# A change to a kernel

A Trainium2 kernel in raw Bass. Each change is traced through the code before it is run; then its result is given, and at the end why.

## The inputs

From the reference program:

~~~python
kernel_name = 'mk_adaln_ffn_d2_seqx_r8_b864f3'
~~~

The reference program's inputs, by name, type and shape:

~~~text
x: float32 [32, 128, 128]
cond_1024: float32 [32, 128]
L0_cond_W_z: float32 [128, 128]
L0_cond_U_z: float32 [128, 128]
L0_cond_C_z: float32 [128, 128]
L0_cond_b_z: float32 [128]
L0_cond_W_r: float32 [128, 128]
L0_cond_U_r: float32 [128, 128]
L0_cond_C_r: float32 [128, 128]
L0_cond_b_r: float32 [128]
L0_cond_W: float32 [128, 128]
L0_cond_U: float32 [128, 128]
L0_cond_C: float32 [128, 128]
L0_cond_b: float32 [128]
L0_ffn_rW: float32 [128, 8]
L0_ffn_rb: float32 [8]
L0_ffn_W1: float32 [8, 128, 512]
L0_ffn_b1: float32 [8, 512]
L0_ffn_W2: float32 [8, 512, 128]
L0_ffn_b2: float32 [8, 128]
L0_ffn_sW1: float32 [2, 128, 512]
L0_ffn_sb1: float32 [2, 512]
L0_ffn_sW2: float32 [2, 512, 128]
L0_ffn_sb2: float32 [2, 128]
L1_cond_Wq1: float32 [128, 128]
L1_cond_bq1: float32 [128]
L1_cond_Wq2: float32 [128, 128]
L1_cond_bq2: float32 [128]
L1_cond_Wk1: float32 [128, 128]
L1_cond_bk1: float32 [128]
L1_cond_Wk2: float32 [128, 128]
L1_cond_bk2: float32 [128]
L1_cond_Wv: float32 [256, 128]
L1_cond_bv: float32 [128]
L1_cond_alpha: float32 []
L1_ffn_wg: float32 [128, 8]
L1_ffn_fc1_w: float32 [8, 512, 128]
L1_ffn_fc1_b: float32 [8, 512]
L1_ffn_fc2_w: float32 [8, 512, 128]
L1_ffn_fc2_b: float32 [8, 128]
L1_ffn_ln_gamma: float32 [128]
L1_ffn_ln_beta: float32 [128]
~~~

## The kernel

This version passes the check below. Parts that the changes do not touch are left out, as marked.

~~~python
from contextlib import ExitStack
import numpy as np
import concourse.bass as bass
from concourse import mybir
F32 = mybir.dt.float32
F32R = mybir.dt.float32r
U32 = mybir.dt.uint32
ALU = mybir.AluOpType
ACT = mybir.ActivationFunctionType
AX = mybir.AxisListType
P = 128
B, T = 32, 128
N = B * T
H = 512
HB = H // P
# ... lines 16 to 18 left out
TOPK = 2
STEPS = 8
CH = STEPS * B
NCH = N // CH
CT = CH // P
# ... lines 24 to 35 left out
    if isinstance(value, int) and value <= 0:
        return
    eng.wait_ge(sem, value)
MOE_ROWS = E * N
RW = P + 2
def tile_jobs():
    out, sure = [], 0
    for c in range(NCH):
        while sure < TOPK * (c + 1) - (E - 1):
            out.append(("d", sure, c))
            sure += 1
    for e in range(E):
        if e:
            out.append(("d", sure + e - 1, NCH - 1))
        out.append(("s", e, NCH - 1))
    return out
JOBS = tile_jobs()
NJ = len(JOBS)
DYN_JOBS = [j for j in range(NJ) if JOBS[j][0] == "d"]
ND = len(DYN_JOBS)
SURE = TOPK * NCH - (E - 1)
NJ_SURE = SURE
# ... lines 58 to 81 stand in the diff
    return dict(gates=1, scores=2, second=2, masks=3, share=4, tanh=3, rows=2, rows_out=3, count=4, places=(5, 6))
class Slots:
    def __init__(self):
        self.scan, self.first, self.chunk_half = {}, {}, {}
        self.units, self.first_slot = [], []
        s = 0
        for c in range(NCH):
            for hf in range(2 * STEPS):
                self.scan[s] = (c * STEPS + hf // 2, hf % 2)
                self.chunk_half[s] = (c, hf)
                if 2 * STEPS * c + hf in HALVES:
                    self.place(s, HALVES[2 * STEPS * c + hf])
                s += 1
        for k, u in enumerate(AFTER):
            self.chunk_half[s] = (NCH, k)
            self.place(s, u)
            s += 1
        self.second = {}
        nxt, at = 0, 0
        while nxt < len(self.units):
            if self.first_slot[nxt] + BEHIND <= at:
                self.second[at] = nxt
                nxt += 1
            at += 1
        self.n = at + 8
        second_slot = {u: t for t, u in self.second.items()}
        self.sums, self.sum_of = [], {}
        for u, (kind, a, q) in enumerate(self.units):
            if q == 0:
                self.sums.append((kind, a))
            self.sum_of[u] = len(self.sums) - 1
        self.sum_ends = {second_slot[u] + 1: u for u in range(len(self.units)) if self.is_last(u)}
        self.cols, self.back = {}, {}
# ... lines 115 to 121 stand in the diff
            at = self.slot_of(c + 1, 0)
            self.split[at], self.split[at + 1] = (c, 0), (c, 1)
        self.send = {}
        for at, j in self.back.items():
            self.send[at + 2] = j
        self.pick = {}
        for t, j in enumerate(DYN_JOBS):
            c = JOBS[j][2]
            k = t - min(v for v in range(ND) if JOBS[DYN_JOBS[v]][2] == c)
            at = self.slot_of(c + 1, 10 if c + 1 < NCH else 8) + 3 * k
            for part in range(3):
                self.pick[at + part] = (t, part)
    def place(self, s, u):
        self.first[s] = len(self.units)
        self.units.append(u)
        self.first_slot.append(s)
    def slot_of(self, c, hf):
        return next(s for s, x in self.chunk_half.items() if x == (c, hf))
    def is_last(self, u):
        kind, a, q = self.units[u]
        return q == NSH * HB - 1 if kind == "s" else q % HB == HB - 1
    def is_first(self, u):
        kind, a, q = self.units[u]
# ... lines 145 to 150 stand in the diff
def act_has_room(s):
    return s < PLAN.slot_of(NCH, 0)
def w1_turns():
    out = []
    for s in range(PLAN.n):
        if s in PLAN.cols:
            out.append(("t", PLAN.cols[s]))
        if s in PLAN.first:
            out.append(("u", PLAN.first[s]))
    return out
W1_TURNS = w1_turns()
W1_TURN = {x: v for v, x in enumerate(W1_TURNS)}
def events(s):
    return PLAN.chunk_half.get(s, (None, None))
def sessions():
    out = [("x", 0), ("cond", 0)]
    for s in range(PLAN.n):
        c, hf = events(s)
        if c is not None:
            if c == 0 and hf == 2:
                out.append(("vec", 0))
            if c >= 1 and hf == times(c)["gates"]:
                out.append(("gates", c - 1))
            if c >= 1 and hf == times(c)["rows"]:
                out.append(("rows", c - 1))
            if c >= 1 and hf == times(c)["count"]:
                out.append(("rank", c - 1))
            if c < NCH - 1 and hf == 9:
                out.append(("x", c + 1))
    return out
SESSIONS = sessions()
BEFORE = {x: SESSIONS[i - 1] for i, x in enumerate(SESSIONS) if i}
# ... lines 183 to 190 left out
RANK_STEPS, PICK_STEPS, NUMBER_STEPS, LAST_STEPS = 4, 6, 5, 6
def build(nc, d, out):
    with ExitStack() as ctx:
        def sb(name, shape, dt=F32):
            return ctx.enter_context(nc.sbuf_tensor(name, shape, dt))
        def sem(name):
            return ctx.enter_context(nc.semaphore(name))
        bank = [ctx.enter_context(nc.psum_tensor(f"bank{i}", [P, 512], F32)) for i in range(8)]
# ... lines 199 to 243 left out
def load_expert_weights(sp, d, raw, wts_in, e):
    q = e % 2
    sp.dma_start(raw[q][:, 0:H].rearrange("p (m n) -> p m n", m=HB), d["L1_ffn_fc1_w"][e].rearrange("(m p) n -> p m n", p=P)).then_inc(wts_in[q], 16)
    sp.dma_start(raw[q][:, H:2 * H].rearrange("p (m n) -> p m n", m=HB), d["L1_ffn_fc2_w"][e].rearrange("(m p) n -> p m n", p=P)).then_inc(wts_in[q], 16)
# ... lines 248 to 251 left out
def phase_scan(nc, d, m):
    bank, ident, identr, vecs, vecT = m["bank"], m["ident"], m["identr"], m["vecs"], m["vecT"]
# ... lines 254 to 258 left out
    with ExitStack() as ctx:
        def sb(name, shape, dt=F32):
            return ctx.enter_context(nc.sbuf_tensor(name, shape, dt))
        def sem(name):
            m["scan_sems"].append(nc.alloc_semaphore(name=name))
# ... lines 264 to 274 left out
        h = [h_own[c % 2] for c in range(NCH)] + [h_own[1]]
# ... lines 276 to 301 left out
        pos_all = sb("pos_all", [P, NCH * CT * 2], U32)
# ... lines 303 to 322 left out
        tag_to = sb("tag_to", [P, NJ * CT], U32)
        tag_share = sb("tag_share", [P, NJ * CT])
        dw = [sb(f"dw{i}", [P, SW], F32R)[:] for i in range(DW - 1)] + [m["g_all"][:, 6 * H:10 * H]]
        db = [sb(f"db{i}", [P, HB + 1]) for i in range(DW)]
        bias5 = sb("bias5", [P, E * (HB + 1)])
# ... lines 328 to 336 left out
        at = XR * CT * RW
        yT = [wide[:, at + i * CH:at + (i + 1) * CH] for i in range(2)]
        at += 2 * CH
        yrow = [wide[:, at + i * CH:at + (i + 1) * CH] for i in range(YR)]
        at += YR * CH
        yg = [[a[:, 0:GRP * P] for a in hs]] + [[wide[:, at + (2 * i + q) * GRP * P:at + (2 * i + q + 1) * GRP * P] for q in range(TOPK)] for i in range(YG - 1)]
# ... lines 343 to 351 left out
        r_acc = sem("r_acc"); r_tanh = sem("r_tanh"); z_acc = sem("z_acc"); z_tanh = sem("z_tanh"); rh_ready = sem("rh_ready")
        kept_ready = sem("kept_ready"); hh_acc = sem("hh_acc"); hh_tanh = sem("hh_tanh"); zhh_ready = sem("zhh_ready")
        h_ready = sem("h_ready"); h_split = sem("h_split")
        h1_done = sem("h1_done0"); hidden_done = sem("hidden_done"); hi_ready = sem("hi_ready"); lo_done = sem("lo_done0")
        l2_done = sem("l2_done"); y_read = sem("y_read")
        cols_acc = sem("cols_acc"); cols_ready = sem("cols_ready"); yT_ready = sem("yT_ready0"); back_acc = sem("back_acc"); yrow_ready = sem("yrow_ready")
        rows_in = [sem(f"moe_rows_in{i}") for i in range(XR)]; dw_in = [sem(f"dw_in{i}") for i in range(DW)]; db_in = [sem(f"db_in{i}") for i in range(DW)]
        y_sent = [sem(f"y_sent{i}") for i in range(YR)]; tags_ready = sem("tags_ready")
        yg_in = [sem(f"yg_in{i}") for i in range(YG)]; added = sem("added"); mix_acc = sem("mix_acc"); mixed = sem("mixed")
        gate_acc = sem("gate_acc"); gate_step = sem("gate_step"); gate_tanh = sem("gate_tanh"); lg_ready = sem("lg_ready")
        hrow_acc = sem("hrow_acc"); hrow_ready = sem("hrow_ready"); rank_acc = sem("rank_acc0"); rank_step = sem("rank_step"); rank_seen = sem("rank_seen")
        place_ready = sem("place_ready"); number_step = sem("number_step"); pick_step = sem("pick_step"); rem_ready = sem("rem_ready")
        last_step = sem("last_step"); clamped = sem("clamped"); skip_ready = sem("skip_ready"); beyond_ready = sem("beyond_ready")
        sent_h = [sem(f"sent_h{i}") for i in range(2)]
        bias5_ready = sem("bias5_ready"); run_zero = sem("run_zero0")
        small_bank = bank[7]
        xt_cols = small_bank[:, CH:2 * CH]
        xT_bt = xT[:].rearrange("p (t b) -> p b t", b=B)
        y_src = moe_out.rearrange("(q g b p) c -> q g p b c", q=TOPK, b=GRP, p=P)
        def half(a, k):
            return a[:, k * CH:(k + 1) * CH]
# ... lines 373 to 379 stand in the diff
            return half(g_hi[u % 3], u // 3 % 2)
        def glo(u):
            return half(g_lo[u % 3], u // 3 % 2)
        def loaded(e):
            if e < 4:
                return wide[:, e * 2 * H:(e + 1) * 2 * H]
            return x1T[:, (e - 4) * 2 * H:(e - 3) * 2 * H] if e < 8 else xT[:, 8 * CH + (e - 8) * 2 * H:8 * CH + (e - 7) * 2 * H]
        def w_part(e, k):
            return w_all[:, e * SW + k * H:e * SW + (k + 1) * H]
        def v3(a, w):
            return a[:].rearrange("p (k e) -> p k e", e=w)
        def columns_of(c):
            return h_hi[c % 2], h_lo[c % 2]
        def last_unit(kind, c):
            return max(u for u in range(NU0) if PLAN.units[u][0] == kind and PLAN.units[u][1] == c)
        def weights_of(u, layer):
            kind, a, q = PLAN.units[u]
            hb, k = q % HB, 2 * layer - 2
            if is_dynamic(u):
                b_ = dw[DYN_JOBS.index(a) % DW]
                hi, lo = b_[:, k * H:(k + 1) * H], b_[:, (k + 1) * H:(k + 2) * H]
            else:
                e = q // HB if kind == "s" else NSH + JOBS[a][1]
                hi, lo = w_part(e, k), w_part(e, k + 1)
            return hi[:, hb * P:(hb + 1) * P], lo[:, hb * P:(hb + 1) * P]
        def h1_bias(u):
# ... lines 406 to 410 left out
            return vecT[:, R_B1 + HB * JOBS[a][1] + q:R_B1 + HB * JOBS[a][1] + q + 1]
        def is_dynamic(u):
            kind, a, q = PLAN.units[u]
            return kind == "m" and JOBS[a][0] == "d"
# ... lines 415 to 430 left out
        with nc.Block() as block:
            @block.sync
            def _(sp):
                def load_x(n):
                    for k in range(CT):
                        sp.dma_start(xrows[:, k * P:(k + 1) * P],
                                     d["x"][:, n * STEPS + k * STEPS // CT:n * STEPS + (k + 1) * STEPS // CT, :].rearrange("b t c -> t b c")).then_inc(x_in, 16)
# ... lines 438 to 458 left out
                for e in range(NE0):
                    a, b_ = (d["L0_ffn_sW1"][e], d["L0_ffn_sW2"][e]) if e < NSH else (d["L0_ffn_W1"][e - NSH], d["L0_ffn_W2"][e - NSH])
                    sp.dma_start(loaded(e)[:, 0:H], a).then_inc(w_in[e], 16)
                    sp.dma_start(loaded(e)[:, H:2 * H].rearrange("p (m n) -> p m n", m=HB), b_.rearrange("(m p) n -> p m n", p=P)).then_inc(w_in[e], 16)
                    if e == 1:
                        sp.wait_ge(xt_acc, 1)
                        load_x(1)
                fill()
                def next_x(n):
                    sp.wait_ge(xt_acc, n)
                    load_x(n)
                def spare_slots(part):
                    sp.wait_ge(zt_ready, 2)
                    for e in (2 * part, 2 * part + 1):
                        sp.dma_start(slots[(2 * e + 1) * CAP:(2 * e + 2) * CAP, :].rearrange("(p k n) c -> p k (n c)", p=P, n=2),
                                     zt.unsqueeze(1).broadcast_to([P, ST // 2, 2 * ROWW])).then_inc(zeroed, 16)
                    rows = TOPK * N // E
                    for e in (2 * part, 2 * part + 1):
                        sp.dma_start(results[e * rows:(e + 1) * rows, :].rearrange("(p n) c -> p n c", p=P),
                                     zt[:, 0:P].unsqueeze(1).broadcast_to([P, rows // P, P])).then_inc(zeroed, 16)
                def tile_in(j):
                    kind, i, c = JOBS[j]
                    if j == 0 or JOBS[j - 1][2] != c:
                        for k in range(2):
                            sp.wait_ge(sent_h[k], 16 * TOPK * CT * sum(b % 2 == k for b in range(c + 1)))
                    if j >= XR:
# ... lines 485 to 491 stand in the diff
                        row = sp.value_load(tile_er[0:1, 2 * i + 1:2 * i + 2], min_val=0, max_val=MOE_ROWS - CH)
                    sp.dma_start(xr[j % XR], moe_rows[bass.ds(row, CH), :].rearrange("(n p) c -> p n c", p=P)).then_inc(rows_in[j % XR], 16)
                def tile_weights(j):
                    kind, t, c = JOBS[j]
                    if kind == "d":
# ... lines 497 to 502 stand in the diff
                def attention_weights():
                    for dst, src in ((raw[0][:, 0:P], d["L1_cond_Wq2"]), (raw[0][:, P:2 * P], d["L1_cond_Wk2"]),
                                     (raw[0][:, 2 * P:3 * P], d["L1_cond_Wv"][P:2 * P, :]), (m["wv1"][:], d["L1_cond_Wv"][0:P, :]),
                                     (m["bvc"][:], d["L1_cond_bv"].rearrange("(p a) -> p a", a=1)),
                                     (m["beta_b"][:], d["L1_ffn_ln_beta"].rearrange("(a p) -> a p", a=1).broadcast_to([P, P])),
                                     (m["wg"][:], d["L1_ffn_wg"])):
                        sp.dma_start(dst, src).then_inc(m["att_in"], 16)
                first_tile = min(PLAN.chunk_half[s][0] for s in PLAN.cols)
                for n in range(2, first_tile + 2):
                    next_x(n)
                    if n - 2 < 4:
                        spare_slots(n - 2)
                sp.wait_ge(w_lo_dve, 2 * NE0)
                sp.wait_ge(bias5_ready, 2)
                for c in range(first_tile, NCH + 1):
# ... lines 518 to 526 stand in the diff
                    sp.wait_ge(y_sent[i], 16 * CT * len(range(i, NJ, YR)))
                for g in range(NG):
                    if g >= YG:
                        sp.wait_ge(mix_acc, g - YG + 1)
                    for q in range(TOPK):
                        sp.dma_start(yg[g % YG][q].rearrange("p (b c) -> p b c", c=P), y_src[q, g]).then_inc(yg_in[g % YG], 16)
            @block.gpsimd
            def _(gp):
                def high_part(u):
                    gp.wait_ge(hidden_done, HIDDEN_DONE[u])
                    atleast(gp, l2_done, u - 5)
                    gp.tensor_copy(ghi(u), gf(u)).then_inc(hi_ready, 1)
                gp.memset(ident[:], 0.0).then_inc(ident_ready, 1)
                gp.wait_ge(ident_ready, 1)
                gp.affine_select(out=ident[:], in_=ident[:], compare_op=ALU.not_equal, fill=1.0, base=0,
                                 pattern=[[-1, P]], channel_multiplier=1).then_inc(ident_ready, 1)
                gp.iota(iota8[:], pattern=[[1, E]], base=0, channel_multiplier=0, allow_small_or_imprecise_dtypes=True).then_inc(ident_ready, 1)
                gp.memset(lowtri[:], 1.0).then_inc(const_ready, 1)
                gp.wait_ge(const_ready, 1)
                gp.affine_select(out=lowtri[:], in_=lowtri[:], compare_op=ALU.is_ge, fill=0.0, base=0, pattern=[[1, P]],
                                 channel_multiplier=-1).then_inc(const_ready, 1)
                gp.iota(steps_k[:], pattern=[[CH, N // CH]], base=CH, channel_multiplier=0, allow_small_or_imprecise_dtypes=True).then_inc(const_ready, 1)
                gp.iota(slot_i[:], pattern=[[P, CT]], base=0, channel_multiplier=1, allow_small_or_imprecise_dtypes=True).then_inc(const_ready, 1)
                gp.iota(p128[:], pattern=[[1, 1]], base=0, channel_multiplier=P, allow_small_or_imprecise_dtypes=True).then_inc(const_ready, 1)
                gp.iota(number_kq[:], pattern=[[STEPS // CT, CT], [N, TOPK]], base=0, channel_multiplier=0, allow_small_or_imprecise_dtypes=True).then_inc(const_ready, 1)
# ... lines 552 to 557 left out
                def spread(c, o):
                    if o == 0:
                        gp.wait_ge(hrow_ready, c + 1)
                        gp.wait_ge(place_ready, c + 1)
                        gp.wait_ge(gate_step, GATE_STEPS * (c + 1))
                        if c == 0:
                            gp.wait_ge(filled, 16)
                    i = c * CT * TOPK + o
                    gp.indirect_dma_start(out=moe_rows, out_offset=bass.IndirectOffsetOnAxis(ap=pos_all[:, i:i + 1], axis=0),
                                          in_=hrow[c % 2][:, o // TOPK, o % TOPK, :], in_offset=None,
                                          bounds_check=last_row, oob_is_err=False).then_inc(sent_h[c % 2], 16)
                def send(j, k):
                    if k == 0:
                        gp.wait_ge(tags_ready, 2 * (j + 1))
                        gp.wait_ge(yrow_ready, j + 1)
                    i = j * CT + k
                    gp.indirect_dma_start(out=moe_out, out_offset=bass.IndirectOffsetOnAxis(ap=tag_to[:, i:i + 1], axis=0),
                                          in_=yrow[j % YR][:, k * P:(k + 1) * P], in_offset=None,
                                          bounds_check=last_out, oob_is_err=False).then_inc(y_sent[j % YR], 16)
                gp.wait_ge(a1_dve, 5)
                gp.memset(zt, 0.0).then_inc(zt_ready, 1)
                gp.wait_ge(zt_ready, 1)
                gp.memset(zt.rearrange("p (n c) -> p n c", c=ROWW)[:, :, P:ROWW], FAR).then_inc(zt_ready, 1)
                for s in range(PLAN.n):
                    if s - 1 in PLAN.first and not hi_on_act(PLAN.first[s - 1]):
# ... lines 583 to 590 stand in the diff
            @block.tensor
            def _(pe):
                def turn_x(n):
                    pe.wait_ge(x_in, 16 * CT * (n + 1))
                    if n:
                        small_bank_free(pe, "x", n)
                    for k in range(CT):
                        t = pe.transpose(xt_cols[:, k * P:(k + 1) * P], xrows[:, k * P:(k + 1) * P], ident[:])
                    t.then_inc(xt_acc, 1)
                def prefill(n, q):
                    pe.wait_ge(x_split, 2 * n + 2)
                    dst = (half(bank[1], 0), half(bank[0], 0), half(bank[1], 1))[q].rearrange("p (s c) -> p s c", s=STEPS)
                    mm3(pe, dst, wx_hi[:, q * P:(q + 1) * P], wx_lo[:, q * P:(q + 1) * P],
                        x_hi[:].rearrange("p (s b) -> p s b", b=B), x_lo[:].rearrange("p (s b) -> p s b", b=B), q != 2, False)
                    for v in (vb_hi, vb_lo):
                        b_ = v[:, q * B:(q + 1) * B].unsqueeze(1).broadcast_to([P, STEPS, B])
                        t = pe.matmul(dst, identr[:], b_, start=False, stop=False, skip_group_check=True)
                    t.then_inc(prefilled, 1)
                def scan_half(n, hf):
                    c, t = n // STEPS, n % STEPS
                    ts = slice(t * B, (t + 1) * B)
                    last = h[c][:, (t - 1) * B:t * B] if t else h[c - 1][:, CH - B:CH]
                    if hf == 0:
                        pe.wait_ge(h_ready, n + 1)
                        pe.matmul(half(bank[0], 0)[:, ts], uh[:, P:2 * P], last, start=False, stop=False, skip_group_check=True).then_inc(r_acc, 1)
                        pe.matmul(half(bank[1], 0)[:, ts], uh[:, 0:P], last, start=False, stop=False, skip_group_check=True).then_inc(z_acc, 1)
                        if t == STEPS - 1 and c + 1 < NCH:
                            pe.wait_ge(r_tanh, n + 1)
                            prefill(c + 1, 1)
                    else:
                        pe.wait_ge(rh_ready, n + 1)
                        pe.wait_ge(z_tanh, n + 1)
                        pe.matmul(half(bank[1], 1)[:, ts], uh[:, 2 * P:3 * P], rh[:], start=False, stop=False, skip_group_check=True).then_inc(hh_acc, 1)
                def next_chunk(c, hf):
                    if hf == 2 * STEPS - 1 and c + 1 < NCH:
                        pe.wait_ge(hh_tanh, STEPS * (c + 1))
                        prefill(c + 1, 0)
                        return 5
                    if hf == 0:
                        pe.wait_ge(z_tanh, STEPS * c + 1)
                        prefill(c, 2)
                        return 5
                    return 5 if hf == 2 * STEPS - 2 and c + 1 < NCH else 0
                def keep_clock(turn, n):
                    if n > 0:
                        w1_free(turn)
                    for k in range(n):
                        pe.matmul(half(bank[2 + turn % 3], 1), identr[:], identr[:].unsqueeze(1).broadcast_to([P, CT, P]), start=True, stop=True, skip_group_check=True)
# ... lines 639 to 652 left out
                def first_layer(u):
                    kind, a, q = PLAN.units[u]
                    turn = W1_TURN[("u", u)]
                    if kind == "m":
                        x_h, x_l = xs_hi[a % 2], xs_lo[a % 2]
                        if q == 0:
                            pe.wait_ge(cols_ready, 2 * a + 2)
                            if is_dynamic(u):
                                t = DYN_JOBS.index(a)
                                pe.wait_ge(dw_in[t % DW], 16 * (t // DW + 1))
                    else:
                        x_h, x_l = columns_of(a)
                        if q == 0:
                            pe.wait_ge(h_split, 2 * (a + 1))
                            if kind == "s" and a == 0:
                                pe.wait_ge(w_lo_dve, 2 * NSH)
                    w1_free(turn)
                    w_h, w_l = weights_of(u, 1)
                    mm3(pe, w1_bank(turn), w_h, w_l, x_h[:], x_l[:], True, True).then_inc(h1_done, 1)
                def second_layer(u):
                    n = PLAN.sum_of[u]
# ... lines 674 to 685 stand in the diff
                def turn_back(j):
                    n = PLAN.sum_of[PLAN.job_units[j][0]]
                    pe.wait_ge(yT_ready, j + 1)
                    for k in range(CT):
                        t = pe.transpose(y_bank(n, 1)[:, k * P:(k + 1) * P], yT[j % 2][:, k * P:(k + 1) * P], ident[:])
                    t.then_inc(back_acc, 1)
                def gates(c):
                    pe.wait_ge(h_ready, STEPS * (c + 1) + 1)
                    small_bank_free(pe, "gates", c)
                    for k in range(CT):
                        t = pe.matmul(small_bank[:, k * E:(k + 1) * E], h[c][:, k * P:(k + 1) * P], rw[:], start=(k == 0), stop=(k == CT - 1), skip_group_check=True)
                    t.then_inc(gate_acc, 1)
                def turn_h(c):
                    small_bank_free(pe, "rows", c)
                    for k in range(CT):
                        t = pe.transpose(xt_cols[:, k * P:(k + 1) * P], h[c][:, k * P:(k + 1) * P], ident[:])
                    t.then_inc(hrow_acc, 1)
                def count(c):
                    pe.wait_ge(gate_step, GATE_STEPS * c + GATE_MASKS)
                    small_bank_free(pe, "rank", c)
                    total = small_bank[:, CT * E:(CT + 1) * E]
# ... lines 707 to 711 left out
                def mix(g):
# ... lines 713 to 715 left out
                    for k in range(GRP):
                        t = pe.transpose(bank[2 + g % 2][:, k * P:(k + 1) * P], yg[g % YG][0][:, k * P:(k + 1) * P], ident[:])
# ... lines 718 to 724 left out
                for g in range(3):
                    t = pe.matmul(bank[4][:, g * B:(g + 1) * B], cv[:, g * P:(g + 1) * P], condT[:], start=(g == 0), stop=(g == 2), skip_group_check=True)
# ... lines 727 to 731 left out
                for s in range(PLAN.n):
                    if s in PLAN.scan:
                        scan_half(*PLAN.scan[s])
                        done, now = 0, PLAN.chunk_half[s]
                    if s in PLAN.cols:
                        turn_rows(PLAN.cols[s])
                        done, turn = done + CT, turn + 1
                    if s in PLAN.first:
                        first_layer(PLAN.first[s])
# ... lines 741 to 748 left out
                    if c is not None and c < NCH:
                        done += next_chunk(c, hf) + (CT if hf in (1, 3, 9) and c else 0)
                    if c is not None:
# ... lines 752 to 755 left out
                        if c == 0 and hf == 6:
                            pe.wait_ge(a1_in, 80)
                            pe.matmul(bank[5][0:B, 0:P], condT[:], wq1, start=True, stop=True, skip_group_check=True)
                            pe.matmul(bank[5][0:B, P:2 * P], condT[:], wk1, start=False, stop=True, skip_group_check=True).then_inc(a1_pe, 1)
# ... lines 760 to 765 left out
                        if c < NCH - 1 and hf == 9:
                            turn_x(c + 1)
                    if s + 1 in PLAN.scan and s < min(PLAN.cols):
# ... lines 769 to 772 left out
            def _(act):
# ... lines 774 to 795 left out
                def scan_half(n, hf):
                    t = n % STEPS
                    ts = slice(t * B, (t + 1) * B)
                    if hf == 0:
                        act.wait_ge(r_acc, n + 1)
                        act.activation(tr[:], half(bank[0], 0)[:, ts], ACT.Tanh, scale=0.5).then_inc(r_tanh, 1)
                        act.wait_ge(z_acc, n + 1)
                        act.activation(tz[:], half(bank[1], 0)[:, ts], ACT.Tanh, scale=0.5).then_inc(z_tanh, 1)
                    else:
                        act.wait_ge(hh_acc, n + 1)
                        act.activation(hh[:], half(bank[1], 1)[:, ts], ACT.Tanh).then_inc(hh_tanh, 1)
# ... lines 807 to 817 left out
                def high_h(c):
                    hi, lo = columns_of(c)
                    act.wait_ge(h_ready, STEPS * (c + 1) + 1)
# ... lines 821 to 830 left out
                def rows_back(j):
                    n = PLAN.sum_of[PLAN.job_units[j][0]]
# ... lines 833 to 857 left out
                def tile_sum(u):
# ... lines 859 to 861 left out
                    b_ = db[DYN_JOBS.index(j) % DW][:, HB:HB + 1] if is_dynamic(u) else vecT[:, R_B2 + JOBS[j][1]:R_B2 + JOBS[j][1] + 1]
                    act.wait_ge(l2_done, u + 1)
                    atleast(act, back_acc, j - 1)
                    act.activation(yT[j % 2], y_bank(PLAN.sum_of[u], 0), ACT.Identity, bias=b_).then_inc(yT_ready, 1)
                for s in range(PLAN.n):
# ... lines 867 to 869 left out
                    if s in PLAN.split and PLAN.split[s][1] == 0 and PLAN.split[s][0] < NCH - 1:
# ... lines 871 to 873 left out
                    if s - 1 in PLAN.first:
                        hidden(PLAN.first[s - 1])
                    if s - 1 in PLAN.cols and act_has_room(s):
                        high_columns(PLAN.cols[s - 1])
                    if s - 1 in PLAN.back and act_has_room(s):
                        rows_back(PLAN.back[s - 1])
                    if c is not None and c < NCH - 1 and hf == 10:
# ... lines 881 to 883 left out
                    if c is not None:
                        if c == 0 and hf == 4:
                            keep_x(0)
                        if c < NCH - 1 and hf == 12:
# ... lines 888 to 894 left out
            def _(dve):
# ... lines 896 to 902 left out
                def vectors():
# ... lines 904 to 909 left out
                    b5 = bias5[:].rearrange("p (e k) -> p e k", k=HB + 1)
                    dve.tensor_copy(b5[:, :, 0:HB], vecT[:, R_B1:R_B1 + HB * E].rearrange("p (e k) -> p e k", k=HB)).then_inc(bias5_ready, 1)
                    dve.tensor_copy(b5[:, :, HB:HB + 1], vecT[:, R_B2:R_B2 + E].unsqueeze(2)).then_inc(bias5_ready, 1)
                def a1_scores():
                    dve.wait_ge(a1_pe, 1)
                    dve.tensor_tensor(q1, bank[5][0:B, 0:P], bq1, ALU.add).then_inc(a1_dve, 1)
                    dve.tensor_tensor(k1, bank[5][0:B, P:2 * P], bk1, ALU.add).then_inc(a1_dve, 1)
# ... lines 917 to 923 left out
                def scan_half(n, hf):
                    c, t = n // STEPS, n % STEPS
                    last = h[c][:, (t - 1) * B:t * B] if t else h[c - 1][:, CH - B:CH]
                    if hf == 0:
                        dve.wait_ge(r_tanh, n + 1)
# ... lines 929 to 931 left out
                    else:
                        dve.wait_ge(hh_tanh, n + 1)
# ... lines 934 to 941 left out
                def split_h(c, part):
                    hi, lo = columns_of(c)
                    if part == 0 and c == NCH - 1:
                        dve.wait_ge(h_ready, STEPS * (c + 1) + 1)
# ... lines 946 to 959 left out
                def tags(j):
                    to, at = tag_to[:, j * CT:(j + 1) * CT].unsqueeze(2), xr[j % XR][:, :, P:P + 1]
                    kind, i, c = JOBS[j]
                    if kind == "d" and i < SURE:
                        dve.tensor_scalar(to, at, 1.0, None, ALU.mult).then_inc(tags_ready, 1)
                    else:
                        if kind == "s":
                            dve.wait_ge(last_step, LAST_STEPS)
# ... lines 968 to 975 left out
                        dve.scalar_tensor_tensor(out=to, in0=at, scalar=FAR, in1=beyond[:].unsqueeze(2), op0=ALU.add, op1=ALU.add).then_inc(tags_ready, 1)
                    dve.tensor_scalar(tag_share[:, j * CT:(j + 1) * CT].unsqueeze(2), xr[j % XR][:, :, P + 1:RW], 1.0, None, ALU.mult).then_inc(tags_ready, 1)
                def low_part(u):
                    dve.wait_ge(hidden_done, HIDDEN_DONE[u])
                    if not hi_on_act(u):
                        dve.wait_ge(hi_ready, sum(not hi_on_act(v) for v in range(u + 1)))
                    atleast(dve, l2_done, u - 5)
                    dve.tensor_tensor(glo(u), gf(u), ghi(u), ALU.subtract).then_inc(lo_done, 1)
                def summed(u):
# ... lines 985 to 990 left out
                    dve.scalar_tensor_tensor(out=mine, in0=y_bank(PLAN.sum_of[u], 0), scalar=0.5, in1=mine, op0=ALU.mult, op1=ALU.add).then_inc(y_read, 1)
                def rows_back(j):
                    n = PLAN.sum_of[PLAN.job_units[j][0]]
# ... lines 994 to 1020 left out
                def gate_b(c):
# ... lines 1022 to 1028 left out
                    dve.tensor_scalar(hrow[c % 2][:, :, :, P:P + 1], number[:].rearrange("p (k q c) -> p k q c", q=TOPK, c=1), float(STEPS * c), None, ALU.add).then_inc(gate_step, 1)
# ... lines 1030 to 1039 left out
                def places(c, part):
                    n = RANK_STEPS * c
                    if part == 0:
# ... lines 1043 to 1050 left out
                        atleast(dve, pick_step, PICK_STEPS * sum(JOBS[j][2] < c for j in DYN_JOBS))
# ... lines 1052 to 1064 left out
                def pick(t, part):
                    n, c = PICK_STEPS * t, JOBS[DYN_JOBS[t]][2]
                    if part == 0:
                        dve.wait_ge(rem_ready, c + 1)
                        atleast(dve, pick_step, n)
                        if t >= SURE:
                            dve.wait_ge(last_step, 2)
                            dve.tensor_tensor(pick_tab[:, E:2 * E], pick_tab[:, E:2 * E], last_rows[:], ALU.min).then_inc(clamped, 1)
                        dve.tensor_reduce(most[:], rem[:], AX.X, ALU.max).then_inc(pick_step, 1)
                    if part == 1:
                        dve.wait_ge(pick_step, n + 1)
                        atleast(dve, clamped, t - SURE + 1)
                        dve.scalar_tensor_tensor(out=v3(picked, E), in0=rem[:].unsqueeze(1).broadcast_to([P, 3, E]), scalar=most[:], in1=v3(pick_tab, E),
                                                 op0=ALU.is_equal, op1=ALU.mult).then_inc(pick_step, 1)
                        if t >= SURE:
                            dve.tensor_scalar(skip_d[:, t - SURE:t - SURE + 1], most[:], -1000.0, 1000.0 * CH, ALU.mult, ALU.add).then_inc(skip_ready, 1)
                        dve.wait_ge(pick_step, n + 2)
                        dve.tensor_reduce(pick_er[:], v3(picked, E)[:, 0:2, :], AX.X, ALU.add).then_inc(pick_step, 1)
                    if part == 2:
                        dve.tensor_tensor(rem[:], rem[:], picked[:, 2 * E:3 * E], ALU.subtract).then_inc(pick_step, 1)
                        dve.tensor_tensor(pick_tab[:, E:2 * E], pick_tab[:, E:2 * E], picked[:, 2 * E:3 * E], ALU.add).then_inc(pick_step, 1)
                        dve.wait_ge(pick_step, n + 3)
                        dve.tensor_scalar(tile_er[:, 2 * t:2 * t + 2], pick_er[:], 1.0, None, ALU.mult).then_inc(pick_step, 1)
                def last_tiles():
                    dve.wait_ge(rank_seen, NCH)
                    dve.tensor_scalar(spare_rows[:], run[:], float(-CH), 0.0, ALU.add, ALU.max).then_inc(last_step, 1)
                    dve.wait_ge(last_step, 1)
                    dve.scalar_tensor_tensor(out=last_rows[:], in0=iota8[:], scalar=float(N), in1=spare_rows[:], op0=ALU.mult, op1=ALU.add).then_inc(last_step, 1)
                    dve.wait_ge(last_step, 2)
                    dve.tensor_scalar(last_rows_u[:], last_rows[:], 1.0, None, ALU.mult).then_inc(last_step, 1)
                    dve.tensor_tensor(v3(whole, N // CH), run[:].unsqueeze(2).broadcast_to([P, E, N // CH]), steps_k[:].unsqueeze(1).broadcast_to([P, E, N // CH]), ALU.is_ge).then_inc(last_step, 1)
                    dve.wait_ge(last_step, 4)
                    dve.tensor_reduce(whole_n[:], v3(whole, N // CH), AX.X, ALU.add).then_inc(last_step, 1)
                    dve.wait_ge(last_step, 5)
                    dve.scalar_tensor_tensor(out=skip_s[:], in0=whole_n[:], scalar=float(CH), in1=spare_rows[:], op0=ALU.mult, op1=ALU.subtract).then_inc(last_step, 1)
# ... lines 1100 to 1102 left out
                def finish(g):
                    dve.wait_ge(mix_acc, g + 1)
                    dve.wait_ge(y_read, NCH)
                    dve.tensor_tensor(x1T[:, g * GRP * P:(g + 1) * GRP * P].rearrange("p (b t) -> p b t", b=GRP), xT_bt[:, g * GRP:(g + 1) * GRP, :],
                                      bank[2 + g % 2][:].rearrange("p (b t) -> p b t", b=GRP), ALU.add).then_inc(mixed, 1)
# ... lines 1108 to 1121 left out
                for g in range(3):
                    dve.tensor_scalar(vb[:, g * B:(g + 1) * B], bank[4][:, g * B:(g + 1) * B], bcol[:, g:g + 1], None, ALU.add).then_inc(setup_dve, 1)
# ... lines 1124 to 1135 left out
                for s in range(PLAN.n):
# ... lines 1137 to 1143 left out
                    if s - 1 in PLAN.cols:
                        columns(PLAN.cols[s - 1], not act_has_room(s))
                        tags(PLAN.cols[s - 1])
                    if s - 3 in PLAN.first:
                        low_part(PLAN.first[s - 3])
# ... lines 1149 to 1152 left out
                    if c is not None:
# ... lines 1154 to 1169 left out
                        if (c, hf) == (NCH, 7):
                            last_tiles()
                        if c < NCH - 1 and hf in (10, 11):
# ... lines 1173 to 1180 left out
def phase_attention(nc, d, m):
    bank, ident, identr, vecT = m["bank"], m["ident"], m["identr"], m["vecT"]
# ... lines 1183 to 1194 left out
    with ExitStack() as ctx:
        def sb(name, shape, dt=F32):
            return ctx.enter_context(nc.sbuf_tensor(name, shape, dt))
        def sem(name):
            return ctx.enter_context(nc.semaphore(name))
# ... lines 1200 to 1237 left out
        bq, bk, bv0, bv1, bs, bt, bh, bm = bank
# ... lines 1239 to 1562 left out
def phase_experts_norm(nc, d, m, out):
    bank, ident, vecT = m["bank"], m["ident"], m["vecT"]
# ... lines 1565 to 1572 left out
    UN = [(s, hb) for s in range(3) for hb in range(HB)]
    NU = len(UN)
    NY = len(NCK)
    with ExitStack() as ctx:
        def sb(name, shape, dt=F32):
            return ctx.enter_context(nc.sbuf_tensor(name, shape, dt))
        def sem(name):
            return ctx.enter_context(nc.semaphore(name))
# ... lines 1581 to 1587 left out
        b1c = [sb(f"b1c{i}", [P, HB + 1]) for i in range(2)]
# ... lines 1589 to 1597 left out
        xbank = [bank[0], bank[1]]
        hbank = [bank[2], bank[3], bank[4]]
        ybank = [bank[5], bank[6]]
        rbank = bank[7]
# ... lines 1602 to 1638 left out
        with nc.Block() as block:
# ... lines 1640 to 1693 left out
            def _(pe):
                def columns(e, q, half, k):
                    t0, nt = TILES[k]
                    atleast(pe, rows_in[q] if k else head_in[q], 16 * half)
# ... lines 1698 to 1704 left out
                def fc1(e, q, half):
                    atleast(pe, wts_in[q], 32 * half)
                    if not isinstance(e, int) or e:
                        atleast(pe, xe_ready, 6 * e + 4)
                    for j in range(HB):
                        t = pe.transpose(xbank[1][:, j * P:(j + 1) * P], raw[q][:, j * P:(j + 1) * P], ident[:])
                    t.then_inc(fc1_acc, 1)
                def first(e, q, u):
                    s, hb = UN[u]
                    c0, w = NCK[s]
                    if hb == 0:
# ... lines 1716 to 1719 left out
                    a = slice(WB[q] + hb * P, WB[q] + (hb + 1) * P)
                    b_ = slice(XB[q] + c0, XB[q] + c0 + w)
                    mm3(pe, hbank[u % 3][:, 0:w], w_hi[:, a], w_lo[:, a], w_hi[:, b_], w_lo[:, b_], True, True).then_inc(h1_done, 1)
                def second_(e, q, u):
                    s, hb = UN[u]
# ... lines 1725 to 1727 left out
                    if hb == 0:
                        atleast(pe, yT_ready, NY * e + s - 1)
                    atleast(pe, lo_done, NU * e + u + 1)
                    a = slice(WB[q] + H + hb * P, WB[q] + H + (hb + 1) * P)
                    mm3(pe, ybank[(q + s) % 2][:, 0:w], w_hi[:, a], w_lo[:, a], g_hi[u % 4][:, 0:w], g_lo[u % 4][:, 0:w], hb == 0, hb == HB - 1).then_inc(y_done, 1)
# ... lines 1733 to 1739 left out
                def turn(e, q, pair, more):
                    for u in range(NU):
                        first(e, q, u)
# ... lines 1743 to 1764 left out
            def _(act):
# ... lines 1766 to 1769 left out
                def results_out(e, q, s):
                    w = NCK[s][1]
                    atleast(act, y_done, NU * e + HB * (s + 1))
                    atleast(act, yr_acc, NY * e + s - 1)
                    act.activation(yT[(q + s) % 2][:, 0:w], ybank[(q + s) % 2][:, 0:w], ACT.Identity, bias=b1c[q][:, HB:HB + 1]).then_inc(yT_ready, 1)
                def turn(e, q, pair, more):
                    for u in range(NU):
                        s, hb = UN[u]
# ... lines 1778 to 1783 left out
                        b_ = b1c[q][:, hb:hb + 1]
# ... lines 1785 to 1829 left out
            def _(dve):
                def biases(e, q):
                    atleast(dve, yT_ready, NY * (e - 1))
                    atleast(dve, silu_done, 2 * NU * (e - 1))
                    dve.tensor_scalar(b1c[q][:, 0:HB], vecT[:, bass.ds(R_FB1 + HB * e, HB)], 1.0, None, ALU.mult)
                    dve.tensor_scalar(b1c[q][:, HB:HB + 1], vecT[:, bass.ds(R_FB2 + e, 1)], 1.0, None, ALU.mult).then_inc(bias_ready, 1)
                def destinations(e, q, half):
                    atleast(dve, sent[q], 16 * ST * (half - 1))
                    atleast(dve, touch, NY * (e - 1))
                    atleast(dve, rows_in[q], 16 * half)
                    atleast(dve, head_in[q], 16 * half)
# ... lines 1841 to 1855 left out
                def fc2(e, q, half):
                    atleast(dve, wts_in[q], 32 * half)
# ... lines 1858 to 1866 left out
                def turn(e, q, pair, more):
                    for u in range(NU):
# ... lines 1869 to 1876 left out
                        if more:
                            half = pair + q + 1
                            if u in X_AT:
                                columns(e + 1, 1 - q, X_AT[u])
                            if u == 5:
                                fc2(e + 1, 1 - q, half)
                            if u == FC1_AT - 1:
                                biases(e + 1, 1 - q)
                                destinations(e + 1, 1 - q, half)
# ... lines 1886 to 1952 left out
def kernel(**inputs):
# ... lines 1954 to 1961 left out
    out = nc.dram_tensor("out", (B, T, P), F32, kind="ExternalOutput").ap()
    build(nc, d, out)
    return run_bass_kernel_spmd(nc, [arrays], core_ids=[0]).results[0]["out"]
~~~

## The check

Each version is built for the chip and then run in the instruction-level simulator with its race detector on. The run must end, and the outputs must be finite and agree with the reference within bounds. A version can fail by a data race, a semaphore race, a deadlock, NaN or inf, wrong values, a read of memory that it has not written, or a refusal by the build. The simulator fills memory that was never written with NaN and refuses most reads of bytes that still belong to an earlier tile.

## Change 1, to the kernel above

~~~diff
--- before.py
+++ after.py
@@ -58,24 +58,24 @@
 BEHIND = 5
 SW = 4 * H
 XR, YR, YG, DW = 3, 3, 3, 3
-SHARED_HALF, TILE_HALF = 3, 11
+SHARED_HALF, TILE_HALF, LATE_HALF = 3, 11, 7
 def shared_units(c):
     return [("s", c, q) for q in range(NSH * HB)]
 def planned_halves():
     at = {}
     first = min(c for kind, i, c in JOBS) + 2
-    for c in range(NCH - 1):
+    for c in range(NCH - 2):
         for q, u in enumerate(shared_units(c)):
             at[2 * STEPS * (c + 1) + SHARED_HALF + (2 * q if c + 1 < first else q)] = u
     for j, (kind, i, c) in enumerate(JOBS):
         if c <= NCH - 3:
             k = j - min(v for v in range(NJ) if JOBS[v][2] == c)
             for hb in range(HB):
-                at[2 * STEPS * (c + 2) + TILE_HALF + HB * k + hb] = ("m", j, hb)
+                at[2 * STEPS * (c + 2) + (TILE_HALF if c < NCH - 3 else LATE_HALF) + HB * k + hb] = ("m", j, hb)
     return at
 HALVES = planned_halves()
 AFTER = [HALVES[x] for x in sorted(HALVES) if x >= 2 * STEPS * NCH]
-AFTER += shared_units(NCH - 1) + [("m", j, hb) for j in range(NJ) if JOBS[j][2] >= NCH - 2 for hb in range(HB)]
+AFTER += shared_units(NCH - 2) + shared_units(NCH - 1) + [("m", j, hb) for j in range(NJ) if JOBS[j][2] >= NCH - 2 for hb in range(HB)]
 def times(c):
     if c < NCH:
         return dict(gates=1, scores=2, second=3, masks=4, share=5, tanh=4, rows=3, rows_out=4, count=6, places=(7, 9))
@@ -115,7 +115,7 @@
         self.job_units = [[u for u, x in enumerate(self.units) if x[:2] == ("m", j)] for j in range(NJ)]
         for j in range(NJ):
             first = self.first_slot[self.job_units[j][0]]
-            self.cols[first - (3 if first < self.slot_of(NCH, 2) else 5)] = j
+            self.cols[first - (3 if first < self.slot_of(NCH, 2) else 4)] = j
             self.back[second_slot[self.job_units[j][-1]] + 3] = j
         self.split = {}
         for c in range(NCH):
@@ -145,6 +145,17 @@
         return q == 0 if kind == "s" else q % HB == 0
 PLAN = Slots()
 NU0 = len(PLAN.units)
+def sum_banks():
+    out, late = [], 0
+    for n, (kind, a) in enumerate(PLAN.sums):
+        first = next(u for u in range(NU0) if PLAN.sum_of[u] == n)
+        if PLAN.first_slot[first] < PLAN.slot_of(NCH, 0) + 2 * BEHIND:
+            out.append(5 + n % 2)
+        else:
+            out.append((0, 1, 5, 6)[late % 4])
+            late += 1
+    return out
+Y_BANK = sum_banks()
 def hi_on_act(u):
     return PLAN.first_slot[u] >= PLAN.slot_of(NCH, 0)
 HIDDEN_DONE = [sum(2 if hi_on_act(v) else 1 for v in range(u + 1)) for u in range(NU0)]
@@ -373,7 +384,7 @@
         def w1_bank(turn):
             return half(bank[2 + turn % 3], 0)
         def y_bank(n, k):
-            return half(bank[5 + n % 2], k)
+            return half(bank[Y_BANK[n]], k)
         def gf(u):
             return half(g_f[u % 2], u // 2 % 2)
         def ghi(u):
@@ -485,7 +496,7 @@
                         sp.wait_ge(tags_ready, 2 * (j - XR + 1))
                     if kind == "s":
                         if i == 0:
-                            sp.wait_ge(last_step, 3)
+                            sp.wait_ge(last_step, LAST_STEPS)
                         row = sp.value_load(last_rows_u[0:1, i:i + 1], min_val=0, max_val=MOE_ROWS - CH)
                     else:
                         sp.wait_ge(pick_step, PICK_STEPS * (i + 1))
@@ -497,6 +508,7 @@
                         if t >= DW:
                             sp.wait_ge(l2_done, PLAN.job_units[DYN_JOBS[t - DW]][-1] + 1)
                             sp.wait_ge(yT_ready, DYN_JOBS[t - DW] + 1)
+                        sp.wait_ge(pick_step, PICK_STEPS * (t + 1))
                         e = sp.value_load(tile_er[0:1, 2 * t:2 * t + 1], min_val=0, max_val=E - 1)
                         sp.dma_start(dw[t % DW].bitcast(F32), w_all[:, bass.ds(e * SW + NSH * SW, SW)].bitcast(F32)).then_inc(dw_in[t % DW], 16)
                         sp.dma_start(db[t % DW][:], bias5[:, bass.ds(e * (HB + 1), HB + 1)]).then_inc(db_in[t % DW], 16)
@@ -518,9 +530,18 @@
                     if c > first_tile and c + 1 < NCH:
                         next_x(c + 1)
                     for s in sorted(PLAN.cols):
-                        if PLAN.chunk_half[s][0] == c:
-                            tile_in(PLAN.cols[s])
-                            tile_weights(PLAN.cols[s])
+                        j = PLAN.cols[s]
+                        if PLAN.chunk_half[s][0] == c and JOBS[j][2] < NCH - 1:
+                            tile_in(j)
+                            tile_weights(j)
+                first_last = min(j for j in range(NJ) if JOBS[j][2] == NCH - 1)
+                tile_weights(first_last)
+                tile_in(first_last)
+                for j in range(first_last, NJ):
+                    if j + 1 < NJ:
+                        tile_in(j + 1)
+                    if j > first_last:
+                        tile_weights(j)
                 attention_weights()
                 sp.wait_ge(zeroed, 16 * 2 * E)
                 for i in range(YR):
@@ -583,8 +604,11 @@
                         high_part(PLAN.first[s - 1])
                     c, hf = events(s)
                     first = 10 if c is not None and c < NCH else 7
-                    if c is not None and c >= 1 and first <= hf < first + CT * TOPK:
+                    if c is not None and 1 <= c < NCH and first <= hf < first + CT * TOPK:
                         spread(c - 1, hf - first)
+                    if (c, hf) == (NCH, first):
+                        for o in range(CT * TOPK):
+                            spread(NCH - 1, o)
                     for k in range(CT):
                         if s - k in PLAN.send:
                             send(PLAN.send[s - k], k)
@@ -674,12 +698,16 @@
                     if PLAN.is_first(u):
                         if n == 0:
                             pe.wait_ge(a1_dve, 2)
-                        if n >= 2:
-                            kind, a = PLAN.sums[n - 2]
+                        if Y_BANK[n] < 2:
+                            pe.wait_ge(r_tanh, T)
+                            pe.wait_ge(hh_tanh, T)
+                        before = [k for k in range(n) if Y_BANK[k] == Y_BANK[n]]
+                        if before:
+                            kind, a = PLAN.sums[before[-1]]
                             if kind == "m":
                                 pe.wait_ge(yrow_ready, a + 1)
                             else:
-                                pe.wait_ge(y_read, sum(x[0] != "m" for x in PLAN.sums[:n - 1]))
+                                pe.wait_ge(y_read, a + 1)
                     pe.wait_ge(lo_done, u + 1)
                     w_h, w_l = weights_of(u, 2)
                     mm3(pe, y_bank(n, 0), w_h, w_l, ghi(u), glo(u), PLAN.is_first(u), PLAN.is_last(u)).then_inc(l2_done, 1)
~~~

### Trace

1. Hunks in order.
- `planned_halves`/`AFTER`: shared units of chunk NCH-2 move behind the scan; tile jobs of chunk NCH-3 start at half 7.
- `cols`: late lead 5 becomes 4 (xr, xs_hi/lo, w1 banks 2-4).
- `sum_banks`/`Y_BANK`: late sums rotate over banks 0, 1, 5, 6; `y_bank` follows.
- `tile_in`: `last_step` wait 3 becomes 6.
- `tile_weights`: new `pick_step` wait.
- Sync loop: last-chunk jobs leave the chunk loop and get the order weights, rows, then rows(j+1), weights(j).
- GpSimd: the four `spread(NCH-1, o)` all go at (NCH,7).
- `second_layer`: waits on `r_tanh`, `hh_tanh`, and on the previous sum of the same bank.

2. Numbers. N=4096, CH=256, NCH=16, CT=2, HB=4. `spare_slots` gives 16 DMAs against `16 * 2 * E`, so E=8. `TILE_HALF` 11 after `SHARED_HALF` 3 suggests NSH=2. `tile_jobs` yields job 0 at c=3, then two per chunk: jobs 19,20 at c=13; 21,22 at c=14; 23,24 at c=15; then s0=25, d25=26, up to s7=39. NJ=40, SURE=25.

3. Do planned halves collide? Jobs 17,18 (c=12) take slots 235..242, that is chunk 14 halves 11..15 and chunk 15 halves 0..2. Jobs 19,20 take 240+7..240+14 = 247..254. Shared 14 no longer uses chunk 15. No key is written twice and no HALVES key reaches 256. AFTER has 8+8+19*4 = 92 units: shared14 at 256..263, shared15 at 264..271, job 21 at 272, job j at 272+4(j-21). All units still occur once.

4. Columns of shared14 are `columns_of(14)`, h_hi[0]; `split[256]`, `split[257]` write h_hi[1] for chunk 15. Does anything overwrite h_hi[0] before slot 263? No chunk 16 split exists. h_hi[1]'s old readers, shared13, ran at 227..234. Shared15 waits `h_split` 32.

5. `cols`. Job 19: 244; job 20: 248; job 21: 268; job 22: 272; distinct. Job a's columns are made one slot later, f(a)-3. xs_hi[a%2] was last read by job a-2 at f(a)-5, so the pair is free in slot order. For job 23: rows turned at 276, columns at DVE 277, first layer at 280 after `wait_ge(cols_ready, 2 * a + 2)`. Turns: slot 276 takes k (rows) and k+1, 277 takes k+2, 278 takes k+3 and needs columns(23), which DVE performs in its slot 277. The sum of shared15, which comes behind it in that DVE slot, needs l2 from PE slot 276, already issued. No circle. The body of `w1_free` is left out, but `W1_TURN` and the PE loop both take rows before units.

6. Sum banks. Sums before shared14: 14 shared and 21 jobs, so shared14 is n=35 (bank 6), shared15 n=36 (bank 5; its first slot 264 < 266), job 20 n=34 (bank 5). Job 21 late 0 gives bank 0, 22 bank 1, 23 bank 5, 24 bank 6, 25 bank 0.
Shared15's second layer starts at 269; it waits `yrow_ready` 21, whose transposes are at slot 262. Shared14 starts at 261 and waits job 19, turned back at 258. Job 23 waits `y_read` 16, job 24 waits 15: `a + 1` equals the count of shared sums through that one, and `finish` uses `y_read, NCH` for 16. Job 25 waits `yrow_ready` 22. Each is issued earlier in slot order.

7. Banks 0 and 1 against the scan. Could ScalarE still read z in bank 1 half 0? The last z read increments `z_tanh`; PE waits `z_tanh, n + 1` before the last hh matmul, and ScalarE's own hh read follows. `r_tanh, T` and `hh_tanh, T` with T=128=NCH*STEPS cover r and hh. The three readers are closed. Prefills are PE work issued before. Bits: the first matmul of a sum starts with `PLAN.is_first(u)`; the Trainium skill's PSUM page says such a start clears the whole 2 KiB bank's bits. The only other writer of that bank is `turn_back` in half 1, after `yT_ready`, and the next sum waits `yrow_ready`. So no open group loses its bits, and the half-1 reader is finished before PE writes that bank again.

8. Sync order. Chunk loop ends with rows21, weights21, rows22, weights22. Weights22 (t=22) waits l2 of job 19, second slot 255. Then weights(23): job 20's l2 at 259, `yT_ready` 21, `pick_step` 144 from slot 266. Is tile_er ready without rows first? The added wait supplies it; the sixth increment belongs to the tile_er write. Rows23: `sent_h`, tags(20). Rows24: tags(21), DVE slot 269. Rows25: tags(22), slot 273, `last_step` 6, which `last_tiles` reaches at slot 263. Weights24: job 21's l2, slot 280, needed at 284. Rows26: tags(23), slot 277.
PE at slot 284 turns rows25 first, then needs weights24: the queue offers them in that order. For later j, rows(j+1) needs tags(j-2) at f(j-2)-3, before anything depending on weights(j). Final: rows39 needs tags(36), weights38 needs t=28's job 32, weights39 does nothing. No cycle. At j=39 the guard `j + 1 < NJ` stops.

9. Reuse of xr[j%3]: tags(j-3) follow that job's columns on DVE, so PE's transposes are over. dw[t%3] is guarded by `l2_done` and db by `yT_ready`; both waits stay in place ahead of the load.

10. GpSimd. Spread(15) at slot 263 waits `hrow_ready`, `place_ready`, `gate_step`; places are DVE slots (16,5..6). Sends of job 19 are at 260,261 and job 20 at 264,265, so nothing is skipped. Count is still four: `sent_h[1]` totals 8*64=512, as `tile_in(23)` expects. Can these increments satisfy rows21's wait for 448 early? Whether hrow[1] reuse is held until spread(13) has finished is in left-out lines; that reuse is older than this change. PE and GpSimd waits here point to earlier slots.

11. picks for c=15 run at 264..290. Job 38 (t=31) is turned at 336, far later. `PLAN.n` is 361, covering back 355 and sends 357,358.

12. Weighing. No operand, shape or allocation changes illegally. The riskiest new access is the second layer of job 21 into bank 0 and of job 22 into bank 1, closed by `pe.wait_ge(r_tanh, T)` and `pe.wait_ge(hh_tanh, T)`; the new queue order is closed by the added `pick_step` wait. Remaining doubt lies in left-out waits that might assume the old slots. The forecast is a pass.

Verdict before the run: it passes the check (chance of passing: 85 in 100).

### Result

The version passed the check. It also gave the right result on a Trainium2 chip.

## Why change 1 passed

A near version deadlocked:

~~~text
DeadlockException: Deadlock detected!
simulate(): machine quiescent with 5 timeline(s) still parked — deadlock:
  Core 0: DVE waits for PE, PE waits for DVE.
  Core 0: DVE is stuck at I-12768 (EventSemaphore, just before kernel.py:1025): back_acc (Sem159) is 23 and must be >= 24. PE I-6352 (Matmult, kernel.py:718) would add 1, but comes 17 instructions after I-6330, where PE is stuck; 16 more instructions would add to it.
[cut]
~~~

From that version to this one:

~~~diff
--- before.py
+++ after.py
@@ -153,5 +153,5 @@
             out.append(5 + n % 2)
         else:
-            out.append((0, 1, 5 + n % 2, 6 - n % 2)[late % 4])
+            out.append((0, 1, 5, 6)[late % 4])
             late += 1
     return out
~~~

The riskiest point is which earlier sum each late sum has to outlast in its bank. In the code, a tile's `turn_back` comes three PE slots after its last second-layer unit, while the next sum starts one slot after that unit. A late sum therefore must not share a bank with a tile's sum directly before it. Job 23 is sum 39 and job 24 is sum 40.

`(0, 1, 5, 6)[late % 4]` gives them banks 5 and 6, so their predecessors are shared sums 15 and 14, which are read long before. Jobs 21 and 22 take banks 0 and 1.

The near version's `5 + n % 2` at 39 and `6 - n % 2` at 40 both give 6. Job 24, starting at slot 289, then waits `pe.wait_ge(yrow_ready, a + 1)` with value 24, for job 23. Job 23's transposes are at slot 291 on the same PE queue. DVE cannot make that yrow before `back_acc` reaches 24.

The message shows exactly this: `back_acc` is 23 and must be 24, and I-6352, which would add 1, comes 17 instructions after I-6330, where PE is stuck. It does not print PE's own wait, so `yrow_ready` is the likely one. The new bank list prevents that circle.

The trace in hindsight. The forecast was right. Step 6 decided it: "Job 23 waits `y_read` 16, job 24 waits 15", each increment coming earlier in slot order. Recounted, those values and banks hold, as do 40 jobs, 92 late units and `PLAN.n` 361. Step 12 named the first use of banks 0 and 1 as the riskiest access. That is a real risk, but the near run points at the bank distance between neighbouring sums, which step 6 had covered without calling it the danger. The pass supports the open point of step 10, reuse of `hrow`, and that of step 5, the body of `w1_free`; both rested on left-out lines. The chip's right result is a separate finding.

To carry over. When PSUM banks are reassigned among pipelined sums, list each sum's last predecessor in its bank through the change of rule, and check that the PE work which frees that predecessor is queued before the new sum's wait.
